# Reassigning states between the two input paths of the selective scan, and carrying the scan state in pairs

A Trainium2 kernel in raw Bass, reviewed for correctness before it was run.

## The reference

~~~python
import numpy as np
import jax
import jax.numpy as jnp
def _softmax(x, axis=-1):
    return jax.nn.softmax(x, axis=axis)
def _gelu(x):
    return jax.nn.gelu(x, approximate=True)
def _silu(x):
    return jax.nn.silu(x)
def _sigmoid(x):
    return jax.nn.sigmoid(x)
def _layernorm(x, axis=-1, eps=1e-05):
    m = jnp.mean(x, axis=axis, keepdims=True)
    v = jnp.var(x, axis=axis, keepdims=True)
    return (x - m) / jnp.sqrt(v + eps)
def _scatter_add(tgt, idx, src, axis=0):
    return tgt.at[idx].add(src)
def _segment_sum(src, seg, n):
    return jax.ops.segment_sum(src, seg, n)
kernel_name = 'mk_metaformer_d2_conv_nhwc128_r2_1d9582'
def setup_inputs(seed: int=0):
    np.random.seed(seed)
    _w = jnp.asarray
    def _rec_inputs():
        import jax
        import jax.numpy as jnp
        _gk = jax.random.key(seed)
        x = 7.22e-05 + 1 * jax.random.normal(jax.random.fold_in(_gk, 1), (1, 128, 128, 64), jnp.float32)
        return x
    x = _rec_inputs()
    def _L0_conv_setup():
        import jax, jax.numpy as jnp
        import numpy as np
        D = 64
        C = 32
        H = 4
        L = 128
        N = 1
        EPS = 1e-05
        def _layernorm(x, gamma, beta):
            mu = jnp.mean(x, axis=-1, keepdims=True)
            var = jnp.mean(jnp.square(x - mu), axis=-1, keepdims=True)
            return (x - mu) * jax.lax.rsqrt(var + EPS) * gamma + beta
        key = jax.random.key(seed)
        ks = jax.random.split(key, 10)
        pair_rep = jax.random.normal(ks[0], (N, L, L, D), dtype=jnp.float32)
        mask = (jax.random.uniform(ks[1], (N, L, L)) < 0.9).astype(jnp.float32)
        s = 1.0 / np.sqrt(D)
        Wq = jax.random.normal(ks[2], (D, H * C), dtype=jnp.float32) * s
        Wk = jax.random.normal(ks[3], (D, H * C), dtype=jnp.float32) * s
        Wv = jax.random.normal(ks[4], (D, H * C), dtype=jnp.float32) * s
        Wb = jax.random.normal(ks[5], (D, H), dtype=jnp.float32) * s
        Wu = jax.random.normal(ks[6], (D, H * C), dtype=jnp.float32) * s
        bu = jnp.zeros((H * C,), dtype=jnp.float32)
        Wo = jax.random.normal(ks[7], (H * C, D), dtype=jnp.float32) / np.sqrt(H * C)
        bo = jnp.zeros((D,), dtype=jnp.float32)
        gamma = jnp.ones((D,), dtype=jnp.float32)
        beta = jnp.zeros((D,), dtype=jnp.float32)
        return dict(pair_rep=pair_rep, mask=mask, gamma=gamma, beta=beta, Wq=Wq, Wk=Wk, Wv=Wv, Wb=Wb, Wu=Wu, bu=bu, Wo=Wo, bo=bo)
    _L0_conv_all = _L0_conv_setup()
    _L0_conv_in = {k: v for k, v in _L0_conv_all.items() if k in ('mask', 'gamma', 'beta', 'Wq', 'Wk', 'Wv', 'Wb', 'Wu', 'bu', 'Wo', 'bo')}
    del _L0_conv_all
    def _L0_ffn_setup():
        import jax, jax.numpy as jnp
        import numpy as np
        BN_EPS = 1e-05
        key = jax.random.key(seed)
        k1, k2, k3 = jax.random.split(key, 3)
        B, T, I, H = (32, 1024, 64, 64)
        x = jax.random.normal(k1, (B, T, I), dtype=jnp.float32)
        W = jax.random.normal(k2, (H, I), dtype=jnp.float32) * (1.0 / np.sqrt(I))
        V = jnp.linalg.qr(jax.random.normal(k3, (H, H), dtype=jnp.float32))[0]
        gamma = jnp.ones((H,), dtype=jnp.float32)
        beta = jnp.zeros((H,), dtype=jnp.float32)
        return {'x': x, 'W': W, 'V': V, 'gamma': gamma, 'beta': beta}
    _L0_ffn_all = _L0_ffn_setup()
    _L0_ffn_in = {k: v for k, v in _L0_ffn_all.items() if k in ('W', 'V', 'gamma', 'beta')}
    del _L0_ffn_all
    def _L1_conv_setup():
        import jax, jax.numpy as jnp
        from jax import lax
        import numpy as np
        D_MODEL = 64
        D_STATE = 16
        D_CONV = 4
        EXPAND = 2
        D_INNER = EXPAND * D_MODEL
        DT_RANK = (D_MODEL + 15) // 16
        B, H, W = (2, 56, 56)
        def _mamba(x, in_w, conv_w, conv_b, x_w, dt_w, dt_b, A_log, D, out_w):
            Bn, L, _ = x.shape
            xz = x @ in_w.T
            xc, z = jnp.split(xz, 2, axis=-1)
            xt = jnp.transpose(xc, (0, 2, 1))
            xt = lax.conv_general_dilated(xt, conv_w[:, None, :], window_strides=(1,), padding=[(D_CONV - 1, 0)], feature_group_count=D_INNER)
            xt = xt + conv_b[None, :, None]
            xc = jax.nn.silu(jnp.transpose(xt, (0, 2, 1)))
            dbl = xc @ x_w.T
            dt, Bm, Cm = jnp.split(dbl, [DT_RANK, DT_RANK + D_STATE], axis=-1)
            dt = jax.nn.softplus(dt @ dt_w.T + dt_b)
            A = -jnp.exp(A_log)
            dA = jnp.exp(dt[..., None] * A)
            dBx = dt[..., None] * Bm[:, :, None, :] * xc[..., None]
            def step(h, inp):
                dA_t, dBx_t, C_t = inp
                h = dA_t * h + dBx_t
                y = jnp.einsum('bds,bs->bd', h, C_t)
                return (h, y)
            h0 = jnp.zeros((Bn, D_INNER, D_STATE), x.dtype)
            _, ys = lax.scan(step, h0, (jnp.swapaxes(dA, 0, 1), jnp.swapaxes(dBx, 0, 1), jnp.swapaxes(Cm, 0, 1)))
            y = jnp.swapaxes(ys, 0, 1) + xc * D
            y = y * jax.nn.silu(z)
            return y @ out_w.T
        key = jax.random.key(seed)
        ks = jax.random.split(key, 8)
        s = 0.02
        return {'x': jax.random.normal(ks[0], (B, H, W, D_MODEL), jnp.float32), 'in_w': jax.random.normal(ks[1], (2 * D_INNER, D_MODEL), jnp.float32) * s, 'conv_w': jax.random.normal(ks[2], (D_INNER, D_CONV), jnp.float32) * s, 'conv_b': jnp.zeros((D_INNER,), jnp.float32), 'x_w': jax.random.normal(ks[3], (DT_RANK + 2 * D_STATE, D_INNER), jnp.float32) * s, 'dt_w': jax.random.normal(ks[4], (D_INNER, DT_RANK), jnp.float32) * s, 'dt_b': jax.random.normal(ks[5], (D_INNER,), jnp.float32) * 0.1, 'A_log': jnp.tile(jnp.log(jnp.arange(1, D_STATE + 1, dtype=jnp.float32)), (D_INNER, 1)), 'D': jnp.ones((D_INNER,), jnp.float32), 'out_w': jax.random.normal(ks[6], (D_MODEL, D_INNER), jnp.float32) * s}
    _L1_conv_all = _L1_conv_setup()
    _L1_conv_in = {k: v for k, v in _L1_conv_all.items() if k in ('in_w', 'conv_w', 'conv_b', 'x_w', 'dt_w', 'dt_b', 'A_log', 'D', 'out_w')}
    del _L1_conv_all
    def _L1_ffn_setup():
        import jax, jax.numpy as jnp
        import numpy as np
        B, N, D, C, E, K = (8, 4096, 64, 64, 8, 2)
        key = jax.random.key(seed)
        k0, k1, k2 = jax.random.split(key, 3)
        x = jax.random.normal(k0, (B, N, D), dtype=jnp.float32)
        router_w = jax.random.normal(k1, (D, E), dtype=jnp.float32) * 0.05
        router_b = jnp.zeros((E,), dtype=jnp.float32)
        expert_w = jax.random.normal(k2, (E, D, C), dtype=jnp.float32) * (1.0 / np.sqrt(D))
        expert_b = jnp.zeros((E, C), dtype=jnp.float32)
        return {'x': x, 'router_w': router_w, 'router_b': router_b, 'expert_w': expert_w, 'expert_b': expert_b}
    _L1_ffn_all = _L1_ffn_setup()
    _L1_ffn_in = {k: v for k, v in _L1_ffn_all.items() if k in ('router_w', 'router_b', 'expert_w', 'expert_b')}
    del _L1_ffn_all
    return {'x': x, 'L0_conv_mask': _L0_conv_in['mask'], 'L0_conv_gamma': _L0_conv_in['gamma'], 'L0_conv_beta': _L0_conv_in['beta'], 'L0_conv_Wq': _L0_conv_in['Wq'], 'L0_conv_Wk': _L0_conv_in['Wk'], 'L0_conv_Wv': _L0_conv_in['Wv'], 'L0_conv_Wb': _L0_conv_in['Wb'], 'L0_conv_Wu': _L0_conv_in['Wu'], 'L0_conv_bu': _L0_conv_in['bu'], 'L0_conv_Wo': _L0_conv_in['Wo'], 'L0_conv_bo': _L0_conv_in['bo'], 'L0_ffn_W': _L0_ffn_in['W'], 'L0_ffn_V': _L0_ffn_in['V'], 'L0_ffn_gamma': _L0_ffn_in['gamma'], 'L0_ffn_beta': _L0_ffn_in['beta'], 'L1_conv_in_w': _L1_conv_in['in_w'], 'L1_conv_conv_w': _L1_conv_in['conv_w'], 'L1_conv_conv_b': _L1_conv_in['conv_b'], 'L1_conv_x_w': _L1_conv_in['x_w'], 'L1_conv_dt_w': _L1_conv_in['dt_w'], 'L1_conv_dt_b': _L1_conv_in['dt_b'], 'L1_conv_A_log': _L1_conv_in['A_log'], 'L1_conv_D': _L1_conv_in['D'], 'L1_conv_out_w': _L1_conv_in['out_w'], 'L1_ffn_router_w': _L1_ffn_in['router_w'], 'L1_ffn_router_b': _L1_ffn_in['router_b'], 'L1_ffn_expert_w': _L1_ffn_in['expert_w'], 'L1_ffn_expert_b': _L1_ffn_in['expert_b']}
def reference(x, L0_conv_mask, L0_conv_gamma, L0_conv_beta, L0_conv_Wq, L0_conv_Wk, L0_conv_Wv, L0_conv_Wb, L0_conv_Wu, L0_conv_bu, L0_conv_Wo, L0_conv_bo, L0_ffn_W, L0_ffn_V, L0_ffn_gamma, L0_ffn_beta, L1_conv_in_w, L1_conv_conv_w, L1_conv_conv_b, L1_conv_x_w, L1_conv_dt_w, L1_conv_dt_b, L1_conv_A_log, L1_conv_D, L1_conv_out_w, L1_ffn_router_w, L1_ffn_router_b, L1_ffn_expert_w, L1_ffn_expert_b):
    import jax
    import jax.numpy as jnp
    def _L0_conv_ref(pair_rep, mask, gamma, beta, Wq, Wk, Wv, Wb, Wu, bu, Wo, bo):
        import jax, jax.numpy as jnp
        import numpy as np
        D = 64
        C = 32
        H = 4
        L = 128
        N = 1
        EPS = 1e-05
        def _layernorm(x, gamma, beta):
            mu = jnp.mean(x, axis=-1, keepdims=True)
            var = jnp.mean(jnp.square(x - mu), axis=-1, keepdims=True)
            return (x - mu) * jax.lax.rsqrt(var + EPS) * gamma + beta
        x = _layernorm(pair_rep, gamma, beta)
        n, s, _, _ = x.shape
        q = x @ Wq * C ** (-0.5)
        q = q.reshape(n, s, s, H, C)
        k = (x @ Wk).reshape(n, s, s, H, C)
        v = (x @ Wv).reshape(n, s, s, H, C)
        dpa = jnp.einsum('nsqhc,nsvhc->nsqvh', k, q)
        pair_bias = x @ Wb
        bias = 1000000000.0 * (mask - 1.0)
        dpa = dpa + bias[:, None, :, :, None]
        attention = jax.nn.softmax(dpa + pair_bias[:, None], axis=3)
        out = jnp.einsum('nsqvh,nsvhc->nsqhc', attention, v)
        fu = jax.nn.sigmoid(x @ Wu + bu).reshape(n, s, s, H, C)
        out = out * fu
        out = out.reshape(n, s, s, H * C) @ Wo + bo
        out = out * mask[..., None]
        return out
    def _L0_ffn_ref(x, W, V, gamma, beta):
        import jax, jax.numpy as jnp
        import numpy as np
        BN_EPS = 1e-05
        B, T, H = (x.shape[0], x.shape[1], W.shape[0])
        Wx = jnp.einsum('bti,hi->bth', x, W)
        flat = Wx.reshape(B * T, H)
        mean = jnp.mean(flat, axis=0)
        var = jnp.var(flat, axis=0)
        Wx = ((flat - mean) * jax.lax.rsqrt(var + BN_EPS) * gamma + beta).reshape(B, T, H)
        Vt = V.T
        def step(yt, wx_t):
            yt = jax.nn.sigmoid(wx_t + yt @ Vt)
            return (yt, yt)
        y0 = jnp.zeros((B, H), dtype=Wx.dtype)
        _, ys = jax.lax.scan(step, y0, jnp.swapaxes(Wx, 0, 1))
        return jnp.swapaxes(ys, 0, 1)
    def _L1_conv_ref(x, in_w, conv_w, conv_b, x_w, dt_w, dt_b, A_log, D, out_w):
        import jax, jax.numpy as jnp
        from jax import lax
        import numpy as np
        D_MODEL = 64
        D_STATE = 16
        D_CONV = 4
        EXPAND = 2
        D_INNER = EXPAND * D_MODEL
        DT_RANK = (D_MODEL + 15) // 16
        B, H, W = (2, 56, 56)
        def _mamba(x, in_w, conv_w, conv_b, x_w, dt_w, dt_b, A_log, D, out_w):
            Bn, L, _ = x.shape
            xz = x @ in_w.T
            xc, z = jnp.split(xz, 2, axis=-1)
            xt = jnp.transpose(xc, (0, 2, 1))
            xt = lax.conv_general_dilated(xt, conv_w[:, None, :], window_strides=(1,), padding=[(D_CONV - 1, 0)], feature_group_count=D_INNER)
            xt = xt + conv_b[None, :, None]
            xc = jax.nn.silu(jnp.transpose(xt, (0, 2, 1)))
            dbl = xc @ x_w.T
            dt, Bm, Cm = jnp.split(dbl, [DT_RANK, DT_RANK + D_STATE], axis=-1)
            dt = jax.nn.softplus(dt @ dt_w.T + dt_b)
            A = -jnp.exp(A_log)
            dA = jnp.exp(dt[..., None] * A)
            dBx = dt[..., None] * Bm[:, :, None, :] * xc[..., None]
            def step(h, inp):
                dA_t, dBx_t, C_t = inp
                h = dA_t * h + dBx_t
                y = jnp.einsum('bds,bs->bd', h, C_t)
                return (h, y)
            h0 = jnp.zeros((Bn, D_INNER, D_STATE), x.dtype)
            _, ys = lax.scan(step, h0, (jnp.swapaxes(dA, 0, 1), jnp.swapaxes(dBx, 0, 1), jnp.swapaxes(Cm, 0, 1)))
            y = jnp.swapaxes(ys, 0, 1) + xc * D
            y = y * jax.nn.silu(z)
            return y @ out_w.T
        Bn, Hn, Wn, C = x.shape
        x_flat = x.reshape(Bn, Hn * Wn, C)
        params = (in_w, conv_w, conv_b, x_w, dt_w, dt_b, A_log, D, out_w)
        y_fwd = _mamba(x_flat, *params)
        y_bwd = jnp.flip(_mamba(jnp.flip(x_flat, axis=1), *params), axis=1)
        return (y_fwd + y_bwd).reshape(Bn, Hn, Wn, C)
    def _L1_ffn_ref(x, router_w, router_b, expert_w, expert_b):
        import jax, jax.numpy as jnp
        import numpy as np
        B, N, D, C, E, K = (8, 4096, 64, 64, 8, 2)
        router_probs = jax.nn.softmax(x @ router_w + router_b, axis=-1)
        top_p, top_i = jax.lax.top_k(router_probs, K)
        top_p = top_p / jnp.sum(top_p, axis=-1, keepdims=True)
        expert_out = jnp.einsum('bnd,edc->bnec', x, expert_w) + expert_b
        gathered = jnp.take_along_axis(expert_out, top_i[..., None], axis=2)
        return jnp.einsum('bnk,bnkc->bnc', top_p, gathered)
    def _gn(v, G=32, eps=1e-05):
        B_, H_, W_, C_ = v.shape
        g = v.reshape(B_, H_, W_, G, C_ // G)
        m = jnp.mean(g, axis=(1, 2, 4), keepdims=True)
        s = jnp.var(g, axis=(1, 2, 4), keepdims=True)
        return ((g - m) / jnp.sqrt(s + eps)).reshape(v.shape)
    def _ln_c(v, eps=1e-06):
        m = jnp.mean(v, axis=-1, keepdims=True)
        s = jnp.var(v, axis=-1, keepdims=True)
        return (v - m) / jnp.sqrt(s + eps)
    def _ln_t(v, eps=1e-05):
        m = jnp.mean(v, axis=-1, keepdims=True)
        s = jnp.var(v, axis=-1, keepdims=True)
        return (v - m) / jnp.sqrt(s + eps)
    def _to_tokens(v):
        B_, H_, W_, C_ = v.shape
        return v.reshape(B_, H_ * W_, C_)
    def _from_tokens(t, like):
        return t.reshape(like.shape)
    x = x + _L0_conv_ref(_ln_c(x), L0_conv_mask, L0_conv_gamma, L0_conv_beta, L0_conv_Wq, L0_conv_Wk, L0_conv_Wv, L0_conv_Wb, L0_conv_Wu, L0_conv_bu, L0_conv_Wo, L0_conv_bo)
    t = _to_tokens(x)
    t = t + _L0_ffn_ref(_ln_t(t), L0_ffn_W, L0_ffn_V, L0_ffn_gamma, L0_ffn_beta)
    x = _from_tokens(t, x)
    x = x + _L1_conv_ref(_ln_c(x), L1_conv_in_w, L1_conv_conv_w, L1_conv_conv_b, L1_conv_x_w, L1_conv_dt_w, L1_conv_dt_b, L1_conv_A_log, L1_conv_D, L1_conv_out_w)
    t = _to_tokens(x)
    t = t + _L1_ffn_ref(_ln_t(t), L1_ffn_router_w, L1_ffn_router_b, L1_ffn_expert_w, L1_ffn_expert_b)
    x = _from_tokens(t, x)
    return x
_drawn_inputs = setup_inputs
def setup_inputs(seed=0):
    import zlib
    import numpy as np
    out = dict(_drawn_inputs(seed))
    spreads = {'L0_conv_gamma': (1.0, 0.2),
     'L0_conv_beta': (0.0, 0.1),
     'L0_conv_bu': (0.0, 0.1),
     'L0_conv_bo': (0.0, 0.1),
     'L0_ffn_gamma': (1.0, 0.2),
     'L0_ffn_beta': (0.0, 0.1),
     'L1_conv_conv_b': (0.0, 0.417),
     'L1_conv_D': (1.0, 0.6),
     'L1_ffn_router_b': (0.0, 0.1),
     'L1_ffn_expert_b': (0.0, 0.1)}
    factors = {'L1_conv_in_w': 3.464,
     'L1_conv_conv_w': 8.0,
     'L1_conv_x_w': 8.0,
     'L1_conv_dt_w': 21.626,
     'L1_conv_dt_b': 8.0,
     'L1_conv_A_log': 8.0,
     'L1_conv_out_w': 3.516}
    for name, (base, spread) in spreads.items():
        noise = np.random.default_rng([zlib.crc32(name.encode()), seed]).standard_normal(out[name].shape)
        drawn = base * np.exp(spread * noise) if base else spread * noise
        out[name] = jnp.asarray(drawn.astype(out[name].dtype))
    for name, factor in factors.items():
        out[name] = (out[name] * factor).astype(out[name].dtype)
    return out
~~~

## The kernel before

This version passed the check below.

Parts that the change does not touch are left out, as marked.

~~~python
import numpy as np
from contextlib import ExitStack
import concourse.bass as bass
from concourse import mybir
F32 = mybir.dt.float32
BF16 = mybir.dt.bfloat16
I32 = mybir.dt.int32
ACT = mybir.ActivationFunctionType
ALU = mybir.AluOpType
AX = mybir.AxisListType
S = 128
Q = 128
D = 64
T = S * Q
GR = 4
GT = GR * Q
NG = S // GR
HEADS, HC = 4, 32
LAG = 6
NEG = 1.0e9
def need(eng, sem, count):
    if not (isinstance(count, int) and count <= 0):
# ... lines 23 to 34 left out
class Core:
    def __init__(self, nc, ctx):
        self.nc, self.used = nc, []
        def sb(name, shape, dt=F32):
            return ctx.enter_context(nc.sbuf_tensor(name, shape, dt))
# ... lines 40 to 42 left out
    def sem(self, name):
        self.used.append(self.nc.alloc_semaphore(name=name))
# ... lines 45 to 62 left out
def norm_stage(nc, c, name, var_scale, var_add, evacuate, halves=1, twice=False, load=None, more_loads=None,
               more_sets=None, before=None, use=None, keep=None):
    CR, RING = 8, 4
    LAGS = 4 if use is not None else 3
    R = CR // halves
    NCH = S // CR
    GPC = R // GR
    wide = 2 if twice else halves
    with ExitStack() as ctx:
        def sb(n, shape):
            return ctx.enter_context(nc.sbuf_tensor(name + n, shape, F32))
# ... lines 74 to 78 left out
        ps = ctx.enter_context(nc.psum_tensor(name + "_ps", [128, RING, GT], F32))
# ... lines 80 to 119 left out
        def _(dve):
            def step(i, k, j, has):
                if has(0):
                    if load is not None:
                        dve.wait_ge(loaded[j], 16 * halves * (i + 1))
                    need(dve, centred, k - RING + 1)
# ... lines 126 to 141 left out
        def _(act):
            def step(i, k, j, has):
# ... lines 144 to 153 left out
                if has(3):
                    for b in range(GPC):
# ... lines 156 to 159 left out
                        turn = g // RING if i is None else GPC * i + at
                        evacuate(*((g, ps[:, slot, :], slot, turn) if keep is not None else
                                   (g, ps[:, slot, :]) if use is None else (g, ps[:, slot, :], slot))).then_inc(taken, 1)
            act.wait_ge(set_, 1)
            run(act, step)
        @block.gpsimd
        def _(pool):
# ... lines 167 to 180 left out
            run(pool, step)
            if more_sets is not None:
                pool.wait_ge(scaled, NCH)
                pool.wait_ge(set_, (2 if wide == 1 else 1) + more_sets(set_))
        @block.tensor
        def _(pe):
            def step(i, k, j, has):
                if has(2):
                    slot = (j - 2) % RING
                    pe.wait_ge(scaled, k - 1)
                    for b in range(GPC):
# ... lines 192 to 197 left out
                        ins.then_inc(turned, 1)
                if use is not None and has(4):
                    for b in range(GPC):
                        g = (k - 4) * GPC + b
                        pe.wait_ge(taken, g + 1)
                        use(g, (j * GPC + b) % RING)
            if wide == 1:
                pe.wait_ge(set_, 2)
            if before is not None:
                before()
            run(pe, step)
def attention_stage(nc, c, A, x_in):
    with ExitStack() as ctx:
        def sb(name, shape, dt=F32):
            return ctx.enter_context(nc.sbuf_tensor(name, shape, dt))
# ... lines 213 to 253 left out
        with ExitStack() as bctx:
            pairs = bctx.enter_context(nc.psum_tensor("at_pairs", [Q, S, HEADS], F32))
# ... lines 256 to 268 left out
            pb = bctx.enter_context(nc.sbuf_tensor("at_pb", [Q, HEADS, S], F32))
            psb = bctx.enter_context(nc.psum_tensor("at_psb", [128, HEADS, 128], F32))
            pst = bctx.enter_context(nc.psum_tensor("at_pst", [128, 512], F32))
# ... lines 272 to 284 left out
            def _(act):
                act.wait_ge(paired, S)
                nc.scalar.copy(pb[:, :, :], pairs[:, :, :].rearrange("v q h -> v h q")).then_inc(copied, 1)
            @block.vector
            def _(dve):
# ... lines 290 to 313 left out
def attention_rows(nc, c, xT, xg, wq, wk, wvu, wo, bo_all, maskT, bias):
    with ExitStack() as ctx:
        def sb(name, shape, dt=F32):
            return ctx.enter_context(nc.sbuf_tensor(name, shape, dt))
# ... lines 318 to 329 left out
        ps_s = ctx.enter_context(nc.psum_tensor("ar_pss", [128, 2, HEADS, 128], F32))
        ps_p = ctx.enter_context(nc.psum_tensor("ar_psp", [128, GT], F32))
        ps_v = ctx.enter_context(nc.psum_tensor("ar_psv", [128, 512], F32))
        ps_t = ctx.enter_context(nc.psum_tensor("ar_pst", [128, 512], F32))
        ps_o = ctx.enter_context(nc.psum_tensor("ar_pso", [128, 512], F32))
        ps_ot = ctx.enter_context(nc.psum_tensor("ar_psot", [128, 512], F32))
        ps_y = ctx.enter_context(nc.psum_tensor("ar_psy", [128, 512], F32))
# ... lines 337 to 347 left out
        SCALE = float(HC) ** -0.5
# ... lines 349 to 360 left out
        def _(pe):
# ... lines 362 to 399 left out
            def step(r, j, g, k, has, pair):
# ... lines 401 to 410 left out
                if has(5):
                    project_output(r - 5, (j - 5) % GR)
                if pair is not None and j in (1, 2):
                    project(g + 1, 1 - k, j - 1, pair)
            pe.wait_ge(ones_set, 2)
# ... lines 416 to 484 left out
        def _(act):
            def take(g, k, which):
# ... lines 487 to 493 left out
                else:
                    ins = nc.scalar.copy(kT[:, k, :], ps_p[:, :])
                ins.then_inc(g_taken, 1)
            def values(r, j):
                act.wait_ge(vu_made, r + 1)
                need(act, o_made, r - 3)
                nc.scalar.copy(va[:, j, :, 0:HC], ps_v[:, 0:128].rearrange("p (h c) -> p h c", h=HEADS)).then_inc(v_taken, 1)
                need(act, gated, r - 3)
                nc.scalar.activation(gate[:, j, :], ps_v[:, 128:256], ACT.Tanh, scale=0.5).then_inc(g_made, 1)
            def take_turned(r, j):
                act.wait_ge(e_turned, r + 1)
                need(act, o_made, r - 1)
                nc.scalar.copy(exT[:, j % 2, :], ps_t[:, :]).then_inc(e_taken, 1)
            def take_output(r, j):
                act.wait_ge(o_turned, r + 1)
                need(act, y_made, r - 1)
                nc.scalar.copy(ogT[:, j % 2, :], o_t).then_inc(o_taken, 1)
            def exponentiate(r, j):
                act.wait_ge(shifted, r + 1)
                need(act, e_turned, r - 1)
                nc.scalar.activation(ex[:, j % 2, :, :], sc[:, j, :, :], ACT.Exp).then_inc(exped, 1)
            def step(r, j, g, k, has, pair):
                if has(1):
                    exponentiate(r - 1, (j - 1) % GR)
                if pair is not None and j in (2, 3):
                    take(g + 1, 1 - k, j - 2)
                if has(2):
# ... lines 521 to 529 left out
def recurrence_stage(nc, c, W, V, gamma, beta):
    CH, L, HEAD = 512, 32, 16
    HALF = CH // 2
    TOL = 2.0 ** -21
    assert CH * L == T
    with ExitStack() as ctx:
        def sb(name, shape, dt=F32):
            return ctx.enter_context(nc.sbuf_tensor(name, shape, dt))
        n = sb("rn_n", [128, L, HALF])
        y = sb("rn_y", [128, L, HALF])
        def evacuate(g, ps):
            cs = Q // L * GR
            return nc.scalar.copy(n[:, :, bass.ds(g * cs, cs)].rearrange("p j c -> p c j"),
                                  ps.rearrange("p (c j) -> p c j", j=L))
        norm_stage(nc, c, "rn_n", 1.0, 1e-5, evacuate, halves=2)
# ... lines 545 to 554 left out
        with ExitStack() as bctx:
            st = bctx.enter_context(nc.sbuf_tensor("rn_st", [128, 16, 6], F32))
            mv = bctx.enter_context(nc.sbuf_tensor("rn_mv", [128, 2], F32))
            mc = bctx.enter_context(nc.sbuf_tensor("rn_mc", [128, 4], F32))
            ps = bctx.enter_context(nc.psum_tensor("rn_psw", [128, 2, 512], F32))
            pj = bctx.enter_context(nc.psum_tensor("rn_psj", [128, 512], F32))
            pt = bctx.enter_context(nc.psum_tensor("rn_pst", [128, 512], F32))
# ... lines 562 to 637 left out
        with ExitStack() as sctx:
            pu = sctx.enter_context(nc.psum_tensor("rn_psu", [128, 4, 512], F32))
            pe_end = sctx.enter_context(nc.psum_tensor("rn_pse", [128, 512], F32))
            pf = sctx.enter_context(nc.psum_tensor("rn_psf", [128, 512], F32))
            diff = sctx.enter_context(nc.sbuf_tensor("rn_diff", [128, HALF], F32))
            worst = sctx.enter_context(nc.sbuf_tensor("rn_worst", [128, 1], F32))
            worst1 = sctx.enter_context(nc.sbuf_tensor("rn_worst1", [1, 1], F32))
# ... lines 645 to 650 left out
            UN = 4
            def drive(pe, slot, j, first=False):
                return nc.tensor.matmul(pu[:, slot, 0:HALF], lhsT=wT[:, :], rhs=at(n, j), start=True, stop=first)
            def at(tile, j):
                return tile[:, j, :] if isinstance(j, int) else tile[:, bass.ds(j, 1), :].rearrange("p a c -> p (a c)")
            @block.tensor
            def _(pe):
                def step(t, slot, before, summed, stepped):
                    if t is not None:
                        pe.wait_ge(stepped, t)
                    nc.tensor.matmul(pu[:, slot, 0:HALF], lhsT=vT[:, :], rhs=before, start=False,
                                     stop=True).then_inc(summed, 1)
                drive(pe, 0, 0, first=True).then_inc(summed, 1)
                drive(pe, 1, 1)
                step(1, 1, at(y, 0), summed, stepped)
# ... lines 666 to 743 left out
        with ExitStack() as octx:
            ring = octx.enter_context(nc.sbuf_tensor("rn_ring", [128, 2, GR, Q], F32))
            ps = octx.enter_context(nc.psum_tensor("rn_pso", [128, 2, GR, 2, D], F32))
# ... lines 747 to 752 left out
            def _(act):
                def group(g, k):
                    need(act, turned, g - 1)
                    nc.scalar.copy(ring[:, k, :, :].rearrange("p b (c j) -> p (b c) j", j=L),
                                   y[:, :, bass.ds(g * cs, cs)].rearrange("p j c -> p c j")).then_inc(copied, 1)
                group(0, 0)
# ... lines 759 to 771 left out
                group(0, 0)
                group(1, 1)
                with pe.Fori(1, groups // 2) as i:
                    group(2 * i, 0)
                    group(2 * i + 1, 1)
            @block.vector
            def _(dve):
                with dve.Fori(0, groups // 2) as i:
                    for k in range(2):
                        g = 2 * i + k
                        dve.wait_ge(turned, g + 1)
                        for half in range(2):
                            rows = c.x[:, bass.ds(g * GR + half * (S // 2), GR), :]
                            nc.vector.tensor_tensor(rows, rows, ps[:, k, :, half, :], ALU.add).then_inc(added, 1)
                dve.wait_ge(added, 2 * groups)
INNER, STATES, RANK, TAPS = 128, 16, 4, 4
TC = 1024
HALF = TC // 2
RING = 4
C_RING, B_RING, DECAY_RING = 4, 3, 5
DECAY_AHEAD, INJECT_AHEAD, LAG_SUM = 3, 2, 4
BY_G = (2, 5, 7, 10, 13, 15)
BY_V = tuple(s for s in range(16) if s not in BY_G)
NC = T // TC
PAD = 4
BCW = 2 * STATES
FLAT = STATES * TC // 128
def state_space_stage(nc, c, W, y_scratch, rows, nd, split):
    with ExitStack() as ctx:
        def sb(name, shape, dt=F32):
            return ctx.enter_context(nc.sbuf_tensor(name, shape, dt))
        k = dict(
            taps=sb("ss_taps", [128, 2, 2, INNER]),
            z=sb("ss_wz", [D, INNER]), bc=sb("ss_wbc", [INNER, BCW]), dt=sb("ss_wdt", [INNER, INNER]),
            out=sb("ss_wout", [INNER, D]), cb=sb("ss_cb", [INNER, 1]), db=sb("ss_db", [INNER, 1]),
            dd=sb("ss_D", [INNER, 1]), dg=sb("ss_dg", [INNER, INNER]), A=sb("ss_A", [INNER, STATES]),
            sel=sb("ss_sel", [3 * STATES, STATES], BF16))
        zero = sb("ss_zero", [D, PAD + 1])
        with ExitStack() as wctx:
            def wsb(name, shape, dt=F32):
                return wctx.enter_context(nc.sbuf_tensor(name, shape, dt))
            inx, inz = wsb("sw_inx", [INNER, D]), wsb("sw_inz", [INNER, D])
            cw, xw, dtw = wsb("sw_cw", [INNER, TAPS]), wsb("sw_xw", [RANK + BCW, INNER]), wsb("sw_dtw", [RANK, INNER])
            al, ow = wsb("sw_al", [INNER, STATES]), wsb("sw_ow", [D, INNER])
            tp = wsb("sw_tp", [INNER, 2, 2, 2, D])
            ps = wctx.enter_context(nc.psum_tensor("sw_ps", [128, 4, 512], F32))
# ... lines 818 to 883 left out
        with ExitStack() as nctx:
            SLOTS = 4
            turned_n = nctx.enter_context(nc.sbuf_tensor("ss_turned", [D, SLOTS, GT], F32))
            kept = [c.sem("ss_kept%d" % j) for j in range(SLOTS)]
            edged = c.sem("ss_edged")
            def evacuate(g, ps, slot, turn):
                need(nc.scalar, kept[slot], turn if isinstance(turn, int) and turn <= 0 else 16 * turn)
                return nc.scalar.copy(turned_n[:, slot, :], ps[0:D, :])
            def keep(sp, taken):
                with nc.allow_non_contiguous_dma(reason="the zeros beside the first and the last token"):
                    for at in (0, T + PAD + 1):
                        sp.dma_start(nd[:, at:at + PAD + 1 - (at > 0)], zero[:, 0:PAD + 1 - (at > 0)]).then_inc(edged, 16)
                for g in range(NG):
                    sp.wait_ge(taken, g + 1)
                    sp.dma_start(nd[:, PAD + 1 + g * GT:PAD + 1 + (g + 1) * GT],
                                 turned_n[:, g % SLOTS, :]).then_inc(kept[g % SLOTS], 16)
                sp.wait_ge(edged, 32)
                for j in range(SLOTS):
                    sp.wait_ge(kept[j], 16 * (NG // SLOTS))
            norm_stage(nc, c, "ss_n", 1.0, 1e-6, evacuate, keep=keep)
        for way in range(2):
            scan_direction(nc, c, nd, k, way, y_scratch, rows[way], split[way])
def scan_direction(nc, c, nd, k, way, y_scratch, rows, split):
    back = way == 1
    N = "sb_" if back else "sf_"
    U = STATES
    NV, NG_ = len(BY_V), len(BY_G)
    with ExitStack() as ctx:
        def sb(name, shape, dt=F32):
            return ctx.enter_context(nc.sbuf_tensor(N + name, shape, dt))
        def sem(name):
            return c.sem(N + name)
        ns = sb("n", [128, 2, TC + 2 * PAD])
        xc, dt, dtx = sb("xc", [128, 2, TC]), sb("dt", [128, 2, TC]), sb("dtx", [128, 2, TC])
        bcs = sb("bcs", [3 * STATES, 2, TC], BF16)
        brow = sb("brow", [BCW, TC])
        flat, rest = sb("flat", [128, FLAT]), sb("rest", [128, FLAT])
        parts = sb("parts", [128, 3, FLAT], BF16)
        h, hc = sb("h", [128, RING, TC]), sb("hc", [128, RING, TC])
        cc = sb("cc", [128, C_RING, TC])
        dA = sb("dA", [128, DECAY_RING, TC])
        bb, dbx = sb("bb", [128, B_RING, TC]), sb("dbx", [128, B_RING, TC])
        ta, tb, tc = (sb(s, [128, TC]) for s in ("ta", "tb", "tc"))
        state = sb("state", [128, STATES])
        yo = sb("yo", [128, TC])
        if back:
            zs = sb("zs", [128, 2, TC])
            yf = sb("yf", [128, TC])
        bank = lambda name: ctx.enter_context(nc.psum_tensor(N + name, [128, TC], F32))
        p_u = [bank("pu0"), bank("pu1")]
        p_y, p_p = bank("py"), bank("pp")
        b_made, v_injected, g_injected, v_decayed, g_decayed, scanned, kept, read, summed, half_summed = (
            sem(s) for s in ("b_made", "v_inj", "g_inj", "v_dec", "g_dec", "scanned", "kept", "read", "summed",
                             "half_summed"))
        (conv, conv_taken, z_made, z_copied, z_taken, dt_made, relu_made, abs_made, e_made, u_made, log_made, lost_made,
# ... lines 939 to 958 left out
        def run(eng, unit, prepare=(), tail=(), own=()):
            def chunk(n, par, first=False, last=False):
                for s in range(U):
                    unit(n, par, s, first, last)
                    for at, step in prepare:
                        if at == s and not last:
                            step(n + 1, 1 - par)
                    for at, step in tail:
                        if at == s and not first:
                            step(n - 1, 1 - par, last)
                    for at, step in own:
                        if at == s:
                            step(n, par, last)
            for _, step in prepare:
                step(0, 0)
            chunk(0, 0, first=True)
            chunk(1, 1)
            with eng.Fori(1, NC // 2 - 1) as i:
# ... lines 977 to 981 left out
        def _(pe):
# ... lines 983 to 1023 left out
            def spread_b(n, par, s):
                if s == BY_V[0]:
                    pe.wait_ge(p_loaded[par], 8 * (n + 2 - par))
                need(pe, scanned, n * U + s - 1)
                for hf in halves:
                    ins = nc.tensor.matmul(p_u[s % 2][:, hf],
# ... lines 1030 to 1032 left out
            def total(n, par, s):
                if s == 0:
# ... lines 1035 to 1042 left out
                    for hf in halves:
                        nc.tensor.matmul(p_y[:, hf], lhsT=k["dg"][:, :], rhs=xc[:, par, hf], start=not back, stop=False)
                pe.wait_ge(read, n * U + s + 1)
                for hf in halves:
                    ins = nc.tensor.matmul(p_y[:, hf], lhsT=c.ident[:, :], rhs=hc[:, s % RING, hf],
                                           start=False, stop=(s == U - 1))
                    if s == U - 1 and not hf.start:
                        ins.then_inc(half_summed, 1)
                ins.then_inc(summed, 1)
            def project(m, par, last):
# ... lines 1053 to 1060 left out
                ins.then_inc(projected, 1)
            def unit(n, par, s, first, last):
                if first and s == 0 and s in BY_V:
                    spread_b(0, 0, 0)
                m, mpar, ms = after(n, par, s + 1)
                if ms in BY_V and not (last and s == U - 1):
                    spread_b(m, mpar, ms)
                if s >= LAG_SUM:
                    total(n, par, s - LAG_SUM)
                elif not first:
                    total(n - 1, 1 - par, s - LAG_SUM + U)
            a, b = halves
# ... lines 1073 to 1083 left out
        def _(act):
            def take_z(m, par, last):
                act.wait_ge(z_made, m + 1)
                need(act, y_gated, m - 1)
                nc.scalar.copy(zs[:, par, :], p_p[:, :]).then_inc(z_copied, 1)
            def silu_x(m, par):
                act.wait_ge(conv, m + 1)
# ... lines 1091 to 1102 left out
            def softplus_abs(m, par):
                need(act, lost_made, m)
                nc.scalar.activation(ta[:, :], p_p[:, :], ACT.Abs, bias=k["db"][:, :]).then_inc(abs_made, 1)
            def softplus_exp(m, par):
                act.wait_ge(abs_made, m + 1)
                act.wait_ge(relu_made, m + 1)
                nc.scalar.activation(p_p[:, :], ta[:, :], ACT.Exp, scale=-1.0).then_inc(e_made, 1)
            def softplus_one(m, par):
                act.wait_ge(e_made, m + 1)
                nc.scalar.activation(ta[:, :], p_p[:, :], ACT.Identity, bias=c.one[:, :]).then_inc(u_made, 1)
            def softplus_log(m, par):
                act.wait_ge(u_made, m + 1)
                need(act, sum_made, m)
                nc.scalar.activation(tb[:, :], ta[:, :], ACT.Ln).then_inc(log_made, 1)
            def take_dt(m, par):
                act.wait_ge(dt_summed, m + 1)
                need(act, v_decayed, NV * (m - 1))
                need(act, g_decayed, NG_ * (m - 1))
                nc.scalar.copy(dt[:, par, :], p_p[:, :]).then_inc(dt_done, 1)
            def bc_rows(m, par):
                act.wait_ge(bc_made, m + 1)
                need(act, r_stored, 16 * m)
                nc.scalar.copy(brow[:, :], p_p[0:BCW, :]).then_inc(r_copied, 1)
                act.wait_ge(r_copied, m + 1)
                nc.scalar.dma_start(rows[bass.ds(m, 1), :, :].rearrange("a r t -> (a r) t"), brow[:, :]).then_inc(r_stored, 16)
# ... lines 1128 to 1132 left out
            def part_high(m, par):
                act.wait_ge(f_loaded, 16 * (m + 1))
                need(act, p_stored, 16 * m)
                nc.scalar.copy(parts[:, 0, :], flat[:, :]).then_inc(high, 1)
            def part_middle(m, par):
                act.wait_ge(remained, m + 1)
                nc.scalar.copy(parts[:, 1, :], rest[:, :]).then_inc(middle, 1)
            def store_parts(m, par):
                act.wait_ge(lowest, m + 1)
                dst = split[bass.ds(m, 1), :, :, :].rearrange("a k s (b t) -> (a s b) k t", t=FLAT)
                nc.scalar.dma_start(dst, parts[:, :, :]).then_inc(p_stored, 16)
            def load_parts(m, par):
                act.wait_ge(p_stored, 16 * (m + 1))
                need(act, b_made, NV * (m - 1))
                src = split[bass.ds(m, 1), :, :, :].rearrange("a k s t -> (a k s) t")
                nc.scalar.dma_start(bcs[:, par, :], src).then_inc(p_loaded[par], 16)
            def decay_v(n, par, s):
                if s == BY_V[0]:
                    act.wait_ge(dt_done, n + 1)
                need(act, scanned, past(BY_V, n, s, DECAY_RING))
                nc.scalar.activation(dA[:, BY_V.index(s) % DECAY_RING, :], dt[:, par, :], ACT.Exp,
                                     scale=k["A"][:, s:s + 1]).then_inc(v_decayed, 1)
            def decay_g(n, par, s):
                need(act, scanned, n * U + s - 1)
                nc.scalar.activation(p_u[s % 2][:, :], dt[:, par, :], ACT.Exp,
                                     scale=k["A"][:, s:s + 1]).then_inc(g_decayed, 1)
            def keep(n, s):
                act.wait_ge(scanned, n * U + s + 1)
                e = 0 if back else TC - 1
                nc.scalar.copy(state[:, s:s + 1], h[:, s % RING, e:e + 1]).then_inc(kept, 1)
            def take_y(m, par, last):
                need(act, y_stored, 16 * m)
                act.wait_ge(half_summed, m + 1)
                nc.scalar.copy(yo[:, halves[0]], p_y[:, halves[0]]).then_inc(y_taken, 1)
                act.wait_ge(summed, U * (m + 1))
                nc.scalar.copy(yo[:, halves[1]], p_y[:, halves[1]]).then_inc(y_taken, 1)
            def unit(n, par, s, first, last):
                if first and s == 0:
                    for j in range(DECAY_AHEAD):
                        if j in BY_V:
                            decay_v(0, 0, j)
                m, mpar, ms = after(n, par, s + 1)
                if ms in BY_G and not (last and s == U - 1):
                    decay_g(m, mpar, ms)
                m, mpar, ms = after(n, par, s + DECAY_AHEAD)
                if ms in BY_V and not (last and s + DECAY_AHEAD >= U):
                    decay_v(m, mpar, ms)
                if s >= 2:
                    keep(n, s - 2)
                elif not first:
                    keep(n - 1, s - 2 + U)
            act.wait_ge(zeroed, 1)
            prepare = [(1, silu_x), (4, bc_rows), (5, load_flat), (6, part_high), (7, softplus_relu), (7, softplus_abs),
                       (8, softplus_exp), (8, softplus_one), (8, softplus_log), (9, part_middle), (11, store_parts),
                       (11, take_dt), (12, load_parts)]
            exp_log_tables()
            if back:
                run(act, unit, prepare, [(1, silu_z)], [(1, exp_log_tables), (5, take_z)])
                silu_z(NC - 1, 1, True)
            else:
                run(act, unit, prepare[:1] + [(1, exp_log_tables)] + prepare[1:], [(LAG_SUM - 1, take_y)])
                take_y(NC - 1, 1, True)
        @block.gpsimd
        def _(pool):
            def linear_and_log(m, par):
                pool.wait_ge(relu_made, m + 1)
                pool.wait_ge(log_made, m + 1)
                nc.gpsimd.tensor_tensor(tc[:, :], tc[:, :], tb[:, :], ALU.add).then_inc(sum_made, 1)
            def part_rest(m, par):
                pool.wait_ge(high, m + 1)
                need(pool, lowest, m)
                need(pool, middle, m)
                nc.gpsimd.tensor_tensor(rest[:, :], flat[:, :], parts[:, 0, :], ALU.subtract).then_inc(remained, 1)
            def part_low(m, par):
                pool.wait_ge(middle, m + 1)
                pool.wait_ge(remained, m + 1)
                nc.gpsimd.tensor_tensor(parts[:, 2, :], rest[:, :], parts[:, 1, :], ALU.subtract).then_inc(lowest, 1)
            def inject(n, par, s):
                r = BY_G.index(s)
                if r == 0:
                    pool.wait_ge(dtx_done, n + 1)
                pool.wait_ge(b_spread[r % B_RING], 16 * (n * (NG_ // B_RING) + r // B_RING + 1))
                need(pool, scanned, past(BY_G, n, s, B_RING))
                nc.gpsimd.tensor_tensor(dbx[:, r % B_RING, :], dtx[:, par, :], bb[:, r % B_RING, :],
                                        ALU.mult).then_inc(g_injected, 1)
            def read_c(n, s):
                pool.wait_ge(c_spread[s % C_RING], 16 * (n * (U // C_RING) + s // C_RING + 1))
                pool.wait_ge(scanned, n * U + s + 1)
                need(pool, summed, n * U + s + 1 - RING)
                nc.gpsimd.tensor_tensor(hc[:, s % RING, :], h[:, s % RING, :], cc[:, s % C_RING, :],
                                        ALU.mult).then_inc(read, 1)
            def unit(n, par, s, first, last):
                if first and s == 0:
                    for j in range(INJECT_AHEAD):
                        if j in BY_G:
                            inject(0, 0, j)
                m, mpar, ms = after(n, par, s + INJECT_AHEAD)
                if ms in BY_G and not (last and s + INJECT_AHEAD >= U):
                    inject(m, mpar, ms)
                if s:
                    read_c(n, s - 1)
                elif not first:
                    read_c(n - 1, U - 1)
            nc.gpsimd.memset(state[:, :], 0.0).then_inc(zeroed, 1)
            run(pool, unit, [(7, part_rest), (9, linear_and_log), (10, part_low)])
            read_c(NC - 1, U - 1)
        @block.vector
        def _(dve):
# ... lines 1241 to 1255 left out
                need(dve, projected, m)
                dve.wait_ge(z_taken, m + 1)
                dve.wait_ge(summed, U * (m + 1))
                nc.vector.tensor_tensor(yo[:, :], p_y[:, :], zs[:, par, :], ALU.mult).then_inc(y_gated, 1)
            def add_x(m, par, last):
                dve.wait_ge(projected, m + 1)
                rows = TC // Q
                xr = c.x[:, bass.ds(m * -rows + (NC - 1) * rows, rows), :]
                nc.vector.tensor_tensor(xr, xr, p_p[:, 0:rows * D].rearrange("p (r d) -> p r d", d=D),
                                        ALU.add).then_inc(x_done, 1)
            def inject(n, par, s):
                if s == BY_V[0]:
                    dve.wait_ge(dtx_done, n + 1)
                dve.wait_ge(b_made, n * NV + BY_V.index(s) + 1)
                nc.vector.tensor_tensor(p_u[s % 2][:, :], p_u[s % 2][:, :], dtx[:, par, :],
                                        ALU.mult).then_inc(v_injected, 1)
            def unit(n, par, s, first, last):
                if first and s == 0 and s in BY_V:
                    inject(0, 0, 0)
                u = n * U + s
                flow = lambda t: t[:, ::-1] if back else t[:, :]
                need(dve, kept, u + 1 - RING)
                need(dve, read, u + 1 - RING)
                if s in BY_V:
                    r = BY_V.index(s)
                    dve.wait_ge(v_decayed, n * NV + r + 1)
                    dve.wait_ge(v_injected, n * NV + r + 1)
                    decays, inputs = dA[:, r % DECAY_RING, :], p_u[s % 2][:, :]
                else:
                    r = BY_G.index(s)
                    dve.wait_ge(g_injected, n * NG_ + r + 1)
                    dve.wait_ge(g_decayed, n * NG_ + r + 1)
                    decays, inputs = p_u[s % 2][:, :], dbx[:, r % B_RING, :]
                nc.vector.tensor_tensor_scan(out=flow(h[:, s % RING, :]), data0=flow(decays), data1=flow(inputs),
                                             initial=state[:, s:s + 1], op0=ALU.mult, op1=ALU.add).then_inc(scanned, 1)
                m, mpar, ms = after(n, par, s + 1)
                if ms in BY_V and not (last and s == U - 1):
                    inject(m, mpar, ms)
            dve.wait_ge(zeroed, 1)
            run(dve, unit, [(9, lost), (10, step_sum), (12, dt_x)],
                [(LAG_SUM - 1, gate), (14, add_x)] if back else [])
            if back:
                gate(NC - 1, 1, True)
                add_x(NC - 1, 1, True)
        @block.sync
        def _(sp):
            def load_n(m):
# ... lines 1303 to 1306 left out
                W_ = TC + 2 * PAD
# ... lines 1308 to 1318 left out
            def spread_b(n, s):
                r = BY_G.index(s)
                if r == 0:
                    sp.wait_ge(r_stored, 16 * (n + 1))
# ... lines 1323 to 1327 left out
            def load_y(n):
                need(sp, y_joined, n)
                sp.dma_start(yf[:, :], y_scratch[:, base(n):base(n) + TC]).then_inc(y_loaded, 16)
            def chunk(n, first=False, last=False):
                for s in range(U):
                    if s == 8 and not first and not back:
                        store_y(n - 1)
                    if s == 10 and back and not last:
                        load_y(n + 1)
                    m, _, ms = after(n, 0, s + 4)
                    if ms in BY_G and m < NC:
                        spread_b(m, ms)
                    spread_c(n, s)
                    if s == 11 and n + 2 < NC:
                        load_n(n + 2)
            load_n(0)
# ... lines 1344 to 1346 left out
            for s in range(4):
                if s in BY_G:
                    spread_b(0, s)
            chunk(0, first=True)
            for n in range(1, NC - 1):
                chunk(n)
            chunk(NC - 1, last=True)
            if not back:
                store_y(NC - 1)
                sp.wait_ge(y_stored, 16 * NC)
EXPERTS = 8
def experts_stage(nc, c, W, out):
    SLOTS = 4
    with ExitStack() as ctx:
        def sb(name, shape, dt=F32):
            return ctx.enter_context(nc.sbuf_tensor(name, shape, dt))
# ... lines 1363 to 1374 left out
        routes = rctx.enter_context(nc.psum_tensor("er_ps", [Q, S, EXPERTS], F32))
        routed = c.sem("er_routed")
        ones_set = c.sem("ex_ones")
        def evacuate(g, ps, slot):
            need(nc.scalar, routed, GR * (g - SLOTS + 1))
            nc.scalar.copy(xg[0:D, slot, :], ps[0:D, :])
            return nc.scalar.copy(xT[0:D, bass.ds(g * GT, GT)], ps[0:D, :])
        def route(g, slot):
            for j in range(GR):
# ... lines 1384 to 1410 left out
        def rsb(name, shape):
            return rctx.enter_context(nc.sbuf_tensor(name, shape, F32))
# ... lines 1413 to 1466 left out
        with ExitStack() as ectx:
            hw = ectx.enter_context(nc.sbuf_tensor("ee_hw", [Q, GR, 1 + EXPERTS, D], F32))
            ps = ectx.enter_context(nc.psum_tensor("ee_ps", [Q, GR, EXPERTS, D], F32))
# ... lines 1470 to 1492 left out
            def _(act):
                def carry(g):
                    for j in range(GR):
                        r = g * GR + j
                        need(act, summed, r - GR + 1)
                        nc.scalar.copy(hw[:, j, 0:1, :], c.x[:, bass.ds(r, 1), :]).then_inc(carried, 1)
                def store(g):
                    act.wait_ge(summed, GR * (g + 1))
# ... lines 1501 to 1508 left out
            def _(dve):
# ... lines 1510 to 1522 left out
                BEHIND = 2
# ... lines 1524 to 1540 left out
def build(nc, I, out):
    with ExitStack() as ctx:
        c = Core(nc, ctx)
        identity_stage(nc, c)
        A = {n: I["L0_conv_" + n] for n in ("mask", "gamma", "beta", "Wq", "Wk", "Wv", "Wb", "Wu", "bu", "Wo", "bo")}
# ... lines 1546 to 1549 left out
        y = nc.dram_tensor("y_scratch", (INNER, T), F32, kind="Internal").ap()
        W = {n: I["L1_conv_" + n] for n in ("in_w", "conv_w", "conv_b", "x_w", "dt_w", "dt_b", "A_log", "D", "out_w")}
        rows = [nc.dram_tensor("rows_scratch%d" % way, (T // TC, BCW, TC), F32, kind="Internal").ap() for way in range(2)]
        nd = nc.dram_tensor("n_scratch", (D, T + 2 * PAD + 1), F32, kind="Internal").ap()
        split = [nc.dram_tensor("split_scratch%d" % way, (T // TC, 3, STATES, TC), BF16, kind="Internal").ap()
# ... lines 1555 to 1558 left out
_INS = ['x', 'L0_conv_mask', 'L0_conv_gamma', 'L0_conv_beta', 'L0_conv_Wq', 'L0_conv_Wk', 'L0_conv_Wv', 'L0_conv_Wb',
# ... lines 1560 to 1563 left out
_OUT = ((1, 128, 128, 64), 'float32')
def kernel(**inputs):
# ... lines 1566 to 1571 left out
    for name in _INS:
        a = _np.ascontiguousarray(inputs[name])
        arrays[f"in_{name}_dram"] = a
        aps[name] = nc.dram_tensor(f"in_{name}_dram", a.shape, _mybir.dt.from_np(a.dtype), kind="ExternalInput").ap()
    shape, dtype = _OUT
    out = nc.dram_tensor("out_0_dram", shape, _mybir.dt.from_np(_np.dtype(dtype)), kind="ExternalOutput").ap()
# ... lines 1578 to 1581 left out
~~~

## The change

The change moves the six states whose inputs GpSimd makes among the sixteen, starting at state 0, meant to let the ScalarE, GpSimd and VectorE work interleave better. The carried scan state is saved two states per ScalarE copy instead of one, halving those small instructions and the VectorE waits on them. The copies move ahead of the look-ahead decays. The split-B store and load move later in the chunk, the store so that `take_dt` is not held behind it.

~~~diff
--- before.py
+++ after.py
@@ -789,9 +789,9 @@
 HALF = TC // 2
 RING = 4
 C_RING, B_RING, DECAY_RING = 4, 3, 5
 DECAY_AHEAD, INJECT_AHEAD, LAG_SUM = 3, 2, 4
-BY_G = (2, 5, 7, 10, 13, 15)
+BY_G = (0, 3, 6, 9, 11, 14)
 BY_V = tuple(s for s in range(16) if s not in BY_G)
 NC = T // TC
 PAD = 4
 BCW = 2 * STATES
@@ -907,8 +907,9 @@
     back = way == 1
     N = "sb_" if back else "sf_"
     U = STATES
     NV, NG_ = len(BY_V), len(BY_G)
+    PAIRS = U // 2
     with ExitStack() as ctx:
         def sb(name, shape, dt=F32):
             return ctx.enter_context(nc.sbuf_tensor(N + name, shape, dt))
         def sem(name):
@@ -1156,36 +1157,38 @@
                 need(act, scanned, n * U + s - 1)
                 nc.scalar.activation(p_u[s % 2][:, :], dt[:, par, :], ACT.Exp,
                                      scale=k["A"][:, s:s + 1]).then_inc(g_decayed, 1)
             def keep(n, s):
-                act.wait_ge(scanned, n * U + s + 1)
+                act.wait_ge(scanned, n * U + s + 2)
                 e = 0 if back else TC - 1
-                nc.scalar.copy(state[:, s:s + 1], h[:, s % RING, e:e + 1]).then_inc(kept, 1)
+                nc.scalar.copy(state[:, s:s + 2], h[:, s % RING:s % RING + 2, e]).then_inc(kept, 1)
             def take_y(m, par, last):
                 need(act, y_stored, 16 * m)
                 act.wait_ge(half_summed, m + 1)
                 nc.scalar.copy(yo[:, halves[0]], p_y[:, halves[0]]).then_inc(y_taken, 1)
                 act.wait_ge(summed, U * (m + 1))
                 nc.scalar.copy(yo[:, halves[1]], p_y[:, halves[1]]).then_inc(y_taken, 1)
             def unit(n, par, s, first, last):
                 if first and s == 0:
+                    if s in BY_G:
+                        decay_g(0, 0, s)
                     for j in range(DECAY_AHEAD):
                         if j in BY_V:
                             decay_v(0, 0, j)
                 m, mpar, ms = after(n, par, s + 1)
                 if ms in BY_G and not (last and s == U - 1):
                     decay_g(m, mpar, ms)
+                if s % 2 and s >= 3:
+                    keep(n, s - 3)
+                elif s % 2 and not first:
+                    keep(n - 1, s - 3 + U)
                 m, mpar, ms = after(n, par, s + DECAY_AHEAD)
                 if ms in BY_V and not (last and s + DECAY_AHEAD >= U):
                     decay_v(m, mpar, ms)
-                if s >= 2:
-                    keep(n, s - 2)
-                elif not first:
-                    keep(n - 1, s - 2 + U)
             act.wait_ge(zeroed, 1)
             prepare = [(1, silu_x), (4, bc_rows), (5, load_flat), (6, part_high), (7, softplus_relu), (7, softplus_abs),
-                       (8, softplus_exp), (8, softplus_one), (8, softplus_log), (9, part_middle), (11, store_parts),
-                       (11, take_dt), (12, load_parts)]
+                       (8, softplus_exp), (8, softplus_one), (8, softplus_log), (9, part_middle),
+                       (11, take_dt), (12, store_parts), (14, load_parts)]
             exp_log_tables()
             if back:
                 run(act, unit, prepare, [(1, silu_z)], [(1, exp_log_tables), (5, take_z)])
                 silu_z(NC - 1, 1, True)
@@ -1273,9 +1276,10 @@
                 if first and s == 0 and s in BY_V:
                     inject(0, 0, 0)
                 u = n * U + s
                 flow = lambda t: t[:, ::-1] if back else t[:, :]
-                need(dve, kept, u + 1 - RING)
+                if s % 2 == 0:
+                    need(dve, kept, n * PAIRS + (s - RING) // 2 + 1)
                 need(dve, read, u + 1 - RING)
                 if s in BY_V:
                     r = BY_V.index(s)
                     dve.wait_ge(v_decayed, n * NV + r + 1)
~~~

## The check

The check is the build for the chip, then a run in the instruction-level simulator with its race detector on. The run must end, and the outputs must be finite and agree with the reference within bounds. The ways it can end:

A. it passes
B. a data race: two accesses to the same memory (SBUF, PSUM or DRAM) that nothing orders, a PSUM bank conflict among them
C. a semaphore race: a wait that different increments can meet, or an increment or clear that is not ordered with a wait and can change what the wait sees
D. deadlock or hang: instructions wait on each other for ever, whether the build finds the cycle, the simulator stops, or the run times out
E. NaN or inf turns up in an output or on the way
F. wrong values: finite, but they differ from the reference by more than the check allows
G. a read of memory that was never written or still holds another tile's data, or an access out of bounds
H. the build refuses the kernel: no space, an operand or instruction that the hardware rules do not allow, or a check of the builder such as low-precision accumulation
I. the chip stops the program with an error

## The review, before the run

With the new split, `BY_V` is (1,2,4,5,7,8,10,12,13,15). NV stays 10 and NG_ stays 6, so every per-chunk count keeps its size and the rings of 5 and 3 still divide evenly.

**Paired keep: safe.**
- `keep` runs at odd s for pair (s-3, s-2); at s=1 it takes pair 14 of the previous chunk. That gives eight increments per chunk, matching `PAIRS`.
- It waits for `scanned >= n*U + s + 2`, so both scans of the pair are done before `h` is read and `state[:, s:s+2]` is written.
- VectorE at even s waits for `n*PAIRS + (s-RING)//2 + 1`. That is -1 at s=0, 0 at s=2 and 1 at s=4, which is exactly the pair in the slots about to be overwritten. The odd unit that follows is covered by the same wait.
- The pair saved in the previous chunk is long counted when `initial=state[:, s:s+1]` is read.
- s is even, so `s % RING` is 0 or 2 and the slice stays inside four slots. Both operands are [128, 2].

**Deadlock: none found.**
- Scan s (even) needs the keep at ScalarE unit s-1. That keep may sit behind `decay_g(s)`, which needs only scans through s-2. Scan s-1 needs nothing later, because its decay is issued at an earlier ScalarE unit.
- `take_dt` at 11 follows the keep that scan 12 needs.
- `load_parts` at 14 feeds `spread_b(n+1, 1)` on TensorE at unit 0 of the next chunk.
- SP meets `spread_b(n+1, 0)` at s=12. It needs `r_stored` from `bc_rows` at 4 and, by the ring of three, the injection of state 9 at pool unit 7.
- GpSimd's `inject(n+1, 0)` at unit 14 needs `dt_x` from VectorE unit 12.

**PSUM.** `decay_g(t)` and `spread_b(t)` both wait for `scanned >= t-1`, so the previous user of `p_u[t%2]` is finished. TensorE skips its opening spread because 0 is no longer in `BY_V`.

**Least trusted: the opening `decay_g(0, 0, s)`.** It reads `dt[:, 0, :]`, which `take_dt` writes with `nc.scalar.copy(dt[:, par, :], p_p[:, :]).then_inc(dt_done, 1)`.

The only ScalarE wait on `dt_done` is in `decay_v`, under `if s == BY_V[0]`. In the old order `decay_v(0, 0, 0)` took that wait before any `decay_g`. Now `BY_V[0]` is 1 and the new call stands before the loop that calls `decay_v`. Its own guard, `need(act, scanned, n * U + s - 1)`, has count -1 and is skipped.

Later chunks are fine: `decay_v(n, 1)` waits at unit 14, before `decay_g(n, 0)` at unit 15.

Other waits between the copy and this read do not help:
- `store_parts` waits for `lowest`, which GpSimd raises after `middle` and `remained`. Those follow ScalarE only up to `part_middle`, before `take_dt`.
- `load_parts` waits for `p_stored`, raised by a DMA that reads `parts`. That DMA is issued after the copy, but issue does not mean the copy has completed. `bc_rows` waits for `r_copied` before its own DMA for this very reason.
- `dt_x` on VectorE consumes `dt_done`, but nothing returns from it to ScalarE here.

So a ScalarE write and a ScalarE read of the same bytes are ordered only by program order. The kernel elsewhere treats that as insufficient: `softplus_exp` waits for `abs_made`, `softplus_one` for `e_made` and `softplus_log` for `u_made`, all raised by ScalarE itself. The Trainium skill, "VectorE: DVE Perf Modes", likewise reports stale same-engine reads without a semaphore, a ScalarE case among them.

The DMA round trip probably lets the copy land in time, so values would be right. A detector working from ordering would still report it, first in the forward direction.

**Numerics:** the arithmetic is unchanged. States only swap between the GpSimd and split-bf16 input paths, both already used.

Chances: A 17%, B 70%, C 2%, D 4%, E 1%, F 2%, G 1%, H 2%, I 1%.

Forecast: B

## The result

The version failed with a data race.

~~~text
RaceCondition: Single-core race (core 0)
READ(sf_dt) without proper synchronization with prior op WRITE(sf_dt) which is Activation instruction #1087, but this READ is only synchronized with Activation instructions through #1086.
Prior Instruction I-6124 : ACT TensorCopy wait:S[sf_dt_s]>=1 out=[dt.float32@sf_dt_set:[[2048, 128], [1, 1024]]] in=[dt.float32@sf_pp_set:[[1024, 128], [1, 1024]]]  update:S[sf_dt_d]++1
Current Instruction I-6129 : ACT Activation out=[dt.float32@sf_pu0_set:[[1024, 128], [1, 1024]]] in=[dt.float32@sf_dt_set:[[2048, 128], [1, 1024]], 0, dt.float32@ss_A_set:[[16, 128], [1, 1]], 0] func=ActivationFunctionType.Exp  update:S[sf_g_dec]++1
~~~

## The repair

A later version passed the same check. Against the failing version:

~~~diff
--- before.py
+++ after.py
@@ -1148,18 +1148,20 @@
                 src = split[bass.ds(m, 1), :, :, :].rearrange("a k s t -> (a k s) t")
                 nc.scalar.dma_start(bcs[:, par, :], src).then_inc(p_loaded[par], 16)
             def decay_v(n, par, s):
                 if s == BY_V[0]:
                     act.wait_ge(dt_done, n + 1)
                 need(act, scanned, past(BY_V, n, s, DECAY_RING))
                 nc.scalar.activation(dA[:, BY_V.index(s) % DECAY_RING, :], dt[:, par, :], ACT.Exp,
                                      scale=k["A"][:, s:s + 1]).then_inc(v_decayed, 1)
             def decay_g(n, par, s):
+                if s == 0:
+                    act.wait_ge(dt_done, n + 1)
                 need(act, scanned, n * U + s - 1)
                 nc.scalar.activation(p_u[s % 2][:, :], dt[:, par, :], ACT.Exp,
                                      scale=k["A"][:, s:s + 1]).then_inc(g_decayed, 1)
             def keep(n, s):
                 act.wait_ge(scanned, n * U + s + 2)
                 e = 0 if back else TC - 1
                 nc.scalar.copy(state[:, s:s + 2], h[:, s % RING:s % RING + 2, e]).then_inc(kept, 1)
             def take_y(m, par, last):
                 need(act, y_stored, 16 * m)
~~~

## Why

The fault is that the first `decay_g` of a direction reads `dt` without waiting for the copy that fills it.

`take_dt` writes the buffer on ScalarE: `nc.scalar.copy(dt[:, par, :], p_p[:, :]).then_inc(dt_done, 1)`. On that engine the only wait on `dt_done` in the printed code stands in `decay_v`, under `if s == BY_V[0]`. `decay_g` has none. Its one guard is `need(act, scanned, n * U + s - 1)`.

Before the change `BY_V[0]` was 0. The opening loop in `unit` therefore called `decay_v(0, 0, 0)`, which took the wait. The first `decay_g` came only later, for state 2, and lay behind that wait in ScalarE's stream.

With `BY_G = (0, 3, 6, 9, 11, 14)` the first entry of `BY_V` is 1. The new lines `if s in BY_G:` and `decay_g(0, 0, s)` stand ahead of the loop that calls `decay_v`. The guard's count is 0 * 16 + 0 - 1 = -1, so `need` emits nothing. The read of `dt[:, 0, :]` is then issued with no wait on the copy.

The message matches this. The prior instruction is an ACT copy from `sf_pp` into `sf_dt`, which waits for `sf_dt_s` and increments `sf_dt_d`: `take_dt`. The current one is an ACT Exp from `sf_dt` into `sf_pu0`, scaled from `ss_A`, which increments `sf_g_dec` and carries no wait: `decay_g` into `p_u[0]`. The read is ordered behind Activation instructions only through #1086, and the copy is #1087.

That gap of one fits the prologue, where `run` calls every entry of `prepare` in order. `part_middle` stands directly before `take_dt`, with `store_parts` and `load_parts` after it. `store_parts` waits for `lowest`, which GpSimd raises after `middle`, so ordering reaches back to `part_middle`. `load_parts` waits for `p_stored`, raised by a DMA that reads `parts`. That DMA was issued after `take_dt`, but nothing made it wait for the copy to complete. The printed message does not name #1086, so equating it with `part_middle` is a reading of the code.

Later chunks have no such gap. Unit 14 of the chunk before calls `decay_v` for state 1 (14 + 3 = 17), which waits for `dt_done`. Unit 15 then calls `decay_g` for state 0.

The repair adds `if s == 0:` and `act.wait_ge(dt_done, n + 1)` to `decay_g`. For n = 0 it waits for the first increment of `dt_done`, which is attached to the copy itself. This cures the fault, because the read now follows completion of the write. The wait cannot hang on its own, since `take_dt(0, 0)` precedes it on the same engine. For n ≥ 1 it repeats a wait already taken. Since `scan_direction` serves both directions, the backward scan gets it too; the failing run was reported in the forward one, `sf_`, and says nothing of the other.

The repair changes only these two lines. The paired `keep`, the VectorE wait with `PAIRS`, and the later `store_parts` and `load_parts` stayed as they were and passed.

Moving the opening `decay_g` behind the `decay_v` loop would also put it after the wait taken for state 1; not run.

## On a chip

The hazard class is real: the Trainium skill ("VectorE: DVE Perf Modes") reports that a same-engine read of a just-written result without a semaphore came back stale, with one measured case where a ScalarE accumulator output was the next instruction's scale. Here a DMA store and a wait on it stand between copy and read, so the data may well have landed in time. No chip run is shown, so actual harm is possible but not established.

## The review in hindsight

The review named the fault, the place and the letter. The deciding step was to ask who waits for `dt_done` on ScalarE, and to find it only "under `if s == BY_V[0]`", a condition whose state had moved from 0 to 1 while the new call stood before it. It then computed the count of `decay_g`'s own guard as -1, so that guard gave no wait either.

It also refused two tempting substitutes. `lowest` was traced back only as far as `part_middle`, and the `p_stored` wait was set aside because "issue does not mean the copy has completed". The tool's "only synchronized with Activation instructions through #1086", with the copy at #1087, agrees with that.

The parts it called safe, the paired `keep` and the PSUM banks, were left unchanged by the repair and passed.

## What to carry to other kernels

When work is reassigned between two paths, check which path carried the wait for a shared input, and whether it is still the first to read it. A wait tied to the first entry of a list can move when the list changes, so trace the prologue separately from the steady loop, with the guard counts worked out. Do not rely on program order on one engine, or on a DMA issued after the write, to order a read behind that write; look for a wait that proves the write complete, such as one on the writer's own completion increment with a count that includes that write, or for an explicit drain between them.
